# A change to a kernel

A Trainium2 kernel in Tile for eight cores. Each change is traced through the code before it is run; then its result is given, and at the end why.

## The inputs

From the reference program:

~~~python
kernel_name = 'mk_seq_postln_d1_jaxref_r4_92fd38'
_drawn_inputs = setup_float32
def setup_float32(seed: int=0):
    np.random.seed(seed)
    _w = jnp.asarray
    def _L0_attn_setup():
        import jax, jax.numpy as jnp
        import numpy as np
        EMBED_DIM = 256
        PROJ_DIM = 64
        key = jax.random.key(0)
        kx, kq, kk = jax.random.split(key, 3)
        x = jax.random.normal(kx, (8, 1024, EMBED_DIM), dtype=jnp.float32)
        scale = 1.0 / PROJ_DIM ** 0.5
        q_proj = jax.random.normal(kq, (EMBED_DIM, PROJ_DIM), dtype=jnp.float32) * scale
        k_proj = jax.random.normal(kk, (EMBED_DIM, PROJ_DIM), dtype=jnp.float32) * scale
        return {'x': x, 'q_proj': q_proj, 'k_proj': k_proj}
    _L0_attn_in = _L0_attn_setup()
    def _L0_ffn_setup():
        import jax, jax.numpy as jnp
        import numpy as np
        B, S, D, H, E, F, K = (2, 256, 256, 16, 8, 1024, 2)
        EPS = 1e-05
        def _layernorm(x, g, b):
            mu = jnp.mean(x, axis=-1, keepdims=True)
            var = jnp.mean(jnp.square(x - mu), axis=-1, keepdims=True)
            return (x - mu) * jax.lax.rsqrt(var + EPS) * g + b
        key = jax.random.key(0)
        ks = jax.random.split(key, 12)
        w = lambda k, shape: jax.random.normal(k, shape, dtype=jnp.float32) * 0.02
        return {'x': jax.random.normal(ks[0], (B, S, D), dtype=jnp.float32), 'ln1_g': jnp.ones((D,), jnp.float32), 'ln1_b': jnp.zeros((D,), jnp.float32), 'ln2_g': jnp.ones((D,), jnp.float32), 'ln2_b': jnp.zeros((D,), jnp.float32), 'Wq': w(ks[1], (D, D)), 'Wk': w(ks[2], (D, D)), 'Wv': w(ks[3], (D, D)), 'Wo': w(ks[4], (D, D)), 'Wg': w(ks[5], (D, E)), 'W1': w(ks[6], (E, D, F)), 'b1': jnp.zeros((E, F), jnp.float32), 'W2': w(ks[7], (E, F, D)), 'b2': jnp.zeros((E, D), jnp.float32)}
    _L0_ffn_in = _L0_ffn_setup()
    _d = {'L0_attn_x': _L0_attn_in['x'], 'L0_attn_q_proj': _L0_attn_in['q_proj'], 'L0_attn_k_proj': _L0_attn_in['k_proj'], 'L0_ffn_ln1_g': _L0_ffn_in['ln1_g'], 'L0_ffn_ln1_b': _L0_ffn_in['ln1_b'], 'L0_ffn_ln2_g': _L0_ffn_in['ln2_g'], 'L0_ffn_ln2_b': _L0_ffn_in['ln2_b'], 'L0_ffn_Wq': _L0_ffn_in['Wq'], 'L0_ffn_Wk': _L0_ffn_in['Wk'], 'L0_ffn_Wv': _L0_ffn_in['Wv'], 'L0_ffn_Wo': _L0_ffn_in['Wo'], 'L0_ffn_Wg': _L0_ffn_in['Wg'], 'L0_ffn_W1': _L0_ffn_in['W1'], 'L0_ffn_b1': _L0_ffn_in['b1'], 'L0_ffn_W2': _L0_ffn_in['W2'], 'L0_ffn_b2': _L0_ffn_in['b2']}
    _x0 = _d['L0_attn_x']
    _d['L0_attn_x'] = jax.random.normal(jax.random.fold_in(jax.random.key(0), 1), (1, 4096, 256), dtype=_x0.dtype)
    del _x0
    return _d
def setup_float32(seed=0):
    import zlib
    import numpy as np
    out = dict(_drawn_inputs(seed))
    spreads = {'L0_ffn_ln1_g': (1.0, 0.6),
     'L0_ffn_ln1_b': (0.0, 0.8),
     'L0_ffn_ln2_g': (1.0, 0.6),
     'L0_ffn_ln2_b': (0.0, 0.409),
     'L0_ffn_b1': (0.0, 0.618),
     'L0_ffn_b2': (0.0, 0.1)}
    factors = {'L0_ffn_Wq': 8.0, 'L0_ffn_Wk': 8.0}
    for name, (base, spread) in spreads.items():
        noise = np.random.default_rng([zlib.crc32(name.encode()), seed]).standard_normal(out[name].shape)
        drawn = base * np.exp(spread * noise) if base else spread * noise
        out[name] = jnp.asarray(drawn.astype(out[name].dtype))
    for name, factor in factors.items():
        out[name] = (out[name] * factor).astype(out[name].dtype)
    return out
def setup_inputs():
    return {k: jnp.asarray(v).astype(jnp.bfloat16) for k, v in setup_float32(0).items()}
~~~

## The kernel

This version passes the check below.

~~~python
import concourse.bass as bass
import concourse.tile as tile
from concourse import mybir
from concourse.masks import make_identity
BF = mybir.dt.bfloat16
F32 = mybir.dt.float32
U32 = mybir.dt.uint32
ACT = mybir.ActivationFunctionType
ALU = mybir.AluOpType
AX = mybir.AxisListType
GROUPS = [list(range(8))]
EPS = 1e-5
NB = 4
NE = 8
def input_shard_spec():
    return {"L0_attn_x": (None, ("core_a", "core_b", "hbm"), None)}
def kernel(tc, ins, outs):
    nc = tc.nc
    out = outs[0]
    x = ins["L0_attn_x"]
    from contextlib import ExitStack
    with ExitStack() as es:
        const = es.enter_context(tc.sbuf_pool(name="const", bufs=1))
        work = es.enter_context(tc.sbuf_pool(name="work", bufs=2))
        one = es.enter_context(tc.sbuf_pool(name="one", bufs=1))
        pro_cm = tc.sbuf_pool(name="pro", bufs=1)
        pro = pro_cm.__enter__()
        pacc = es.enter_context(tc.psum_pool(name="pacc", bufs=1))
        pms = es.enter_context(tc.psum_pool(name="pms", bufs=1))
        psc_cm = tc.psum_pool(name="psc", bufs=2)
        psc = psc_cm.__enter__()
        nc.scalar.preload_act_table_set("natural_log_exp_and_others")
        def score_tile(shape, dt=F32):
            return psc.tile(shape, dt, name="score", tag="score", padded_shape=None) if False else psc.tile(shape, dt, name="score", tag="score")
        def misc_tile(shape, dt=F32):
            return pms.tile(shape, dt, name="misc", tag="misc")
        ident = const.tile([128, 128], BF, name="ident")
        make_identity(nc, ident[:])
        xs = pro.tile([128, 4, 256], BF, name="xs")
        nc.sync.dma_start(out=xs[:], in_=x[0, :, :].rearrange("(p t) d -> p t d", t=4))
        wqk = pro.tile([128, 2, 2, 64], BF, name="wqk")
        nc.sync.dma_start(out=wqk[:, 0], in_=ins["L0_attn_k_proj"][:, :].rearrange("(c p) e -> p c e", p=128))
        nc.sync.dma_start(out=wqk[:, 1], in_=ins["L0_attn_q_proj"][:, :].rearrange("(c p) e -> p c e", p=128))
        wraw = pro.tile([128, 2, 2, 256], BF, name="wraw")
        nc.scalar.dma_start(out=wraw[:, 0], in_=ins["L0_ffn_Wq"][:, :].rearrange("(c p) e -> p c e", p=128))
        nc.scalar.dma_start(out=wraw[:, 1], in_=ins["L0_ffn_Wk"][:, :].rearrange("(c p) e -> p c e", p=128))
        rows = const.tile([72, 128], BF, name="rows")
        nc.sync.dma_start(out=rows[0:64, :], in_=ins["L0_ffn_b1"][:, :].rearrange("e (c p) -> (e c) p", p=128))
        for n, nm in enumerate(["ln1_g", "ln1_b", "ln2_g", "ln2_b"]):
            nc.sync.dma_start(out=rows[64 + 2 * n : 66 + 2 * n, :], in_=ins["L0_ffn_" + nm][:].rearrange("(c p) -> c p", p=128))
        wv = const.tile([128, 2, 256], BF, name="wv")
        nc.sync.dma_start(out=wv[:], in_=ins["L0_ffn_Wv"][:, :].rearrange("(c p) e -> p c e", p=128))
        wo = const.tile([128, 4, 256], BF, name="wo")
        nc.gpsimd.memset(wo[:], 0.0)
        for j in range(4):
            nc.sync.dma_start(
                out=wo[32 * j : 32 * j + 16, :, :], in_=ins["L0_ffn_Wo"][:, :].rearrange("(g j e) d -> j e g d", g=4, j=4)[j]
            )
        wg = const.tile([128, 2, 8], BF, name="wg")
        nc.sync.dma_start(out=wg[:], in_=ins["L0_ffn_Wg"][:, :].rearrange("(c p) e -> p c e", p=128))
        b2 = const.tile([8, 256], BF, name="b2")
        nc.sync.dma_start(out=b2[:], in_=ins["L0_ffn_b2"][:, :])
        w1 = const.tile([128, 8, 2, 1024], BF, name="w1")
        w2 = const.tile([128, 8, 8, 256], BF, name="w2")
        bones = const.tile([128, 4, 32], BF, name="bones")
        nc.vector.memset(bones[:], 0.0)
        for j in range(4):
            nc.vector.memset(bones[32 * j : 32 * j + 32, j, 16:17], 1.0)
        selc = const.tile([128, 4], BF, name="selc")
        for j in range(4):
            nc.vector.tensor_copy(selc[:, j : j + 1], ident[:, 32 * j + 16 : 32 * j + 17])
        onesc = const.tile([128, 1], BF, name="onesc")
        nc.vector.memset(onesc[:], 1.0)
        eps2 = const.tile([128, 1], F32, name="eps2")
        nc.vector.memset(eps2[:], EPS * EPS)
        epsb = const.tile([128, 1], F32, name="epsb")
        nc.vector.memset(epsb[:], EPS)
        kpad = const.tile([128, 2, 2, 4, 4, 32], BF, name="kpad")
        nc.vector.memset(kpad[:], 0.0)
        iota8 = const.tile([128, 8], F32, name="iota8")
        for e in range(NE):
            nc.vector.memset(iota8[:, e : e + 1], float(e))
        order = tc.manual_schedule(engines={mybir.EngineType.PE, mybir.EngineType.Activation})
        order.__enter__()
        def warm(n):
            p = misc_tile([128, 512])
            for _ in range(n):
                nc.tensor.matmul(p[:], lhsT=ident[:], rhs=kpad[:, 0, 0].rearrange("p g j e -> p (g j e)"), start=True, stop=True)
        xT = pro.tile([128, 2, 4, 128], BF, name="xT", tag="xT")
        for c in range(2):
            pt = score_tile([128, 4, 128], BF)
            for t in range(4):
                nc.tensor.transpose(pt[:, t, :], xs[:, t, c * 128 : c * 128 + 128], ident[:])
            if c == 0:
                nc.vector.tensor_copy(xT[:, 0], pt[:])
            else:
                nc.scalar.copy(xT[:, 1], pt[:])
        pk = misc_tile([128, 4, 64])
        for t in range(4):
            for c in range(2):
                nc.tensor.matmul(pk[:, t, :], lhsT=xT[:, c, t, :], rhs=wqk[:, 0, c, :], start=c == 0, stop=c == 1)
        kp = pro.tile([128, 4, 64], BF, name="kp", tag="kp")
        nc.scalar.activation(kp[:], pk[:], ACT.Exp)
        pq = score_tile([64, 512])
        for c in range(2):
            nc.tensor.matmul(pq[:], lhsT=wqk[:, 1, c, :], rhs=xT[:, c].rearrange("p t k -> p (t k)"), start=c == 0, stop=c == 1)
        pkv = score_tile([64, 256])
        for t in range(4):
            nc.tensor.matmul(pkv[:], lhsT=kp[:, t, :], rhs=xs[:, t, :], start=t == 0, stop=t == 3)
        kvp = pro.tile([64, 256], BF, name="kvp")
        nc.vector.tensor_copy(kvp[:], pkv[:])
        kva = pro.tile([64, 8, 256], BF, name="kva")
        with tc.collective(replica_groups=GROUPS, shared_outs=[kva[:]], sems=1) as cc:
            cc.remote_dma_broadcast_einops(kva[:], kvp[:], remote_sem=cc.sems[0], repeat="R p f -> S p R f")
            cc.wait_inc(cc.sems[0], 16, acquire=[kva[:]])
        qp = pro.tile([64, 512], BF, name="qp")
        nc.scalar.activation(qp[:], pq[:], ACT.Exp)
        for n in range(2):
            nc.vector.tensor_copy(
                kpad[:, n, :, :, :, 0:16], wraw[:, n].rearrange("p c (g j e) -> p c g j e", g=4, j=4)
            )
        vecs = const.tile([128, 72], F32, name="vecs")
        pv = misc_tile([128, 72], BF)
        nc.tensor.transpose(pv[:], rows[:], ident[0:72, 0:72])
        nc.vector.tensor_copy(vecs[:], pv[:])
        b1v = vecs[:, 0:64]
        pcm = misc_tile([128, 4])
        nc.tensor.matmul(pcm[:, 0:1], lhsT=bones[:].rearrange("p a b -> p (a b)"), rhs=onesc[:], start=True, stop=True)
        cm = const.tile([128, 1], F32, name="cm")
        nc.vector.tensor_scalar(cm[:], pcm[:, 0:1], 1.0 / 32, None, op0=ALU.mult)
        ncm = const.tile([128, 1], F32, name="ncm")
        nc.vector.tensor_scalar(ncm[:], pcm[:, 0:1], -1.0 / 32, None, op0=ALU.mult)
        pz = misc_tile([128, 4])
        for t in range(4):
            nc.tensor.matmul(pz[:, t : t + 1], lhsT=qp[:, t * 128 : t * 128 + 128], rhs=onesc[0:64, :], start=True, stop=True, skip_group_check=True)
        zr = const.tile([128, 4], F32, name="zr")
        nc.vector.tensor_scalar(zr[:], pz[:], 1e-8, None, op0=ALU.add)
        nc.vector.reciprocal(zr[:], zr[:])
        pks = misc_tile([64, 256])
        for r in range(8):
            nc.tensor.matmul(pks[:], lhsT=ident[0:64, 0:64], rhs=kva[:, r, :], start=r == 0, stop=r == 7)
        kvs = pro.tile([64, 256], BF, name="kvs")
        nc.vector.tensor_copy(kvs[:], pks[:])
        y = const.tile([128, 4, 256], F32, name="y")
        mv = const.tile([128, 4, 2], F32, name="mv")
        r2 = const.tile([128, 4], F32, name="r2")
        nmr = const.tile([128, 4], F32, name="nmr")
        pns = []
        for u in range(2):
            pn = score_tile([128, 2, 256])
            pns.append(pn)
            for v in range(2):
                t = 2 * u + v
                nc.tensor.matmul(pn[:, v, :], lhsT=qp[:, t * 128 : t * 128 + 128], rhs=kvs[:], start=True, stop=True, skip_group_check=True)
        warm(7)
        hx = pro.tile([128, 4, 256], BF, name="hx")
        hT = const.tile([128, 2, 512], BF, name="hT")
        x1 = y
        for u in range(2):
            for t in (2 * u, 2 * u + 1):
                nc.vector.scalar_tensor_tensor(y[:, t, :], pns[u][:, t - 2 * u, :], zr[:, t : t + 1], xs[:, t, :], op0=ALU.mult, op1=ALU.add)
                st = work.tile([128, 6], F32, name="st")
                nc.vector.bn_stats(st[:], y[:, t, :])
                nc.vector.bn_aggr(mv[:, t, :], st[:])
            sl = slice(2 * u, 2 * u + 2)
            nc.scalar.activation(r2[:, sl], mv[:, sl, 1], ACT.Ln, scale=1.0 + EPS, bias=eps2[:])
            nc.scalar.activation(r2[:, sl], r2[:, sl], ACT.Exp, scale=-0.5)
            if u == 0:
                nc.vector.scalar_tensor_tensor(nmr[:, sl], mv[:, sl, 0], -1.0, r2[:, sl], op0=ALU.mult, op1=ALU.mult)
            for t in (2 * u, 2 * u + 1):
                if u == 0:
                    nc.scalar.activation(hx[:, t, :], y[:, t, :], ACT.Identity, scale=r2[:, t : t + 1], bias=nmr[:, t : t + 1])
                else:
                    nc.vector.tensor_scalar(hx[:, t, :], y[:, t, :], mv[:, t, 0:1], r2[:, t : t + 1], op0=ALU.subtract, op1=ALU.mult)
        for u in range(2):
            ph = score_tile([128, 2, 2, 128], BF)
            for v in range(2):
                for c in range(2):
                    nc.tensor.transpose(ph[:, c, v, :], hx[:, 2 * u + v, c * 128 : c * 128 + 128], ident[:])
            for c in range(2):
                dst = hT[:, c, u * 256 : u * 256 + 256]
                src = ph[:, c].rearrange("p t k -> p (t k)")
                if u == 0:
                    nc.scalar.activation(dst, src, ACT.Identity, scale=vecs[:, 64 + c : 65 + c], bias=vecs[:, 66 + c : 67 + c])
                else:
                    nc.vector.tensor_scalar(dst, src, vecs[:, 64 + c : 65 + c], vecs[:, 66 + c : 67 + c], op0=ALU.mult, op1=ALU.add)
        hall = const.tile([128, 8, 2, 512], BF, name="hall")
        with tc.collective(replica_groups=GROUPS, shared_outs=[hall[:]], sems=1) as cc:
            cc.remote_dma_broadcast_einops(hall[:], hT[:], remote_sem=cc.sems[0], repeat="R p c f -> S p R c f")
            cc.wait_inc(cc.sems[0], 16, acquire=[hall[:]])
        def rstd(dst, var):
            nc.scalar.activation(dst, var, ACT.Ln, bias=epsb[:])
            nc.scalar.activation(dst, dst, ACT.Exp, scale=-0.5)
        KT = const.tile([128, 4, 4096], BF, name="KT")
        V = const.tile([128, 32, 16, 17], BF, name="V")
        nc.gpsimd.memset(V[:, :, :, 16:17], 1.0)
        QT = const.tile([128, 4, 512], BF, name="QT")
        bones2 = bones[:].rearrange("p a b -> p (a b)")
        pid = nc.tensor.partition_id()
        def own(c, o, n):
            return hT[:, c, o : o + n]
        def k_one(s, src, g):
            p = misc_tile([128, 512])
            for c in range(2):
                nc.tensor.matmul(p[:], lhsT=kpad[:, 1, c, g].rearrange("p j e -> p (j e)"), rhs=src(c, 0, 512), start=c == 0, stop=c == 1)
            nc.vector.tensor_scalar(KT[:, g, s * 512 : s * 512 + 512], p[:], cm[:], None, op0=ALU.add)
        def v_proj(s, src, tiles=None):
            for t2 in range(2):
                p = (tiles or misc_tile)([128, 2, 256])
                for u in range(2):
                    t = 2 * t2 + u
                    for c in range(2):
                        nc.tensor.matmul(p[:, u, :], lhsT=src(c, t * 128, 128), rhs=wv[:, c, :], start=c == 0, stop=c == 1)
                nc.vector.tensor_copy(
                    V[:, s * 4 + 2 * t2 : s * 4 + 2 * t2 + 2, :, 0:16], p[:].rearrange("p u (h e) -> p u h e", h=16)
                )
                yield
        def kv_other(s):
            slot = (pid + s) & 7
            def src(c, o, n):
                return hall[:, bass.ds(slot, 1), c, o : o + n].rearrange("p a f -> p (a f)")
            for g in range(4):
                k_one(s, src, g)
                yield
            yield from v_proj(s, src)
        I32 = mybir.dt.int32
        def half_bits(dst, src, scale=1.0):
            nc.vector.tensor_scalar(dst.bitcast(I32), src.bitcast(I32), 0.5, 532487669.0, op0=ALU.mult, op1=ALU.add)
        def q_mm(q, g):
            for c in range(2):
                nc.tensor.matmul(q, lhsT=kpad[:, 0, c, g].rearrange("p j e -> p (j e)"), rhs=hT[:, c, :], start=c == 0, stop=c == 1)
        def k_mm(p, g):
            for c in range(2):
                nc.tensor.matmul(p, lhsT=kpad[:, 1, c, g].rearrange("p j e -> p (j e)"), rhs=hT[:, c, :], start=c == 0, stop=c == 1)
        def v_mm(p, t2):
            for u in range(2):
                t = 2 * t2 + u
                for c in range(2):
                    nc.tensor.matmul(
                        p[:, u * 256 : u * 256 + 256], lhsT=hT[:, c, t * 128 : t * 128 + 128], rhs=wv[:, c, :],
                        start=c == 0, stop=c == 1, skip_group_check=True,
                    )
        def q_shift(g, sq, base, p2):
            nc.tensor.matmul(p2, lhsT=bones2, rhs=sq, start=True, stop=True)
            nq = one.tile([128, 512], F32, name="nq", tag="nq")
            half_bits(nq[:], p2)
            nc.vector.scalar_tensor_tensor(QT[:, g, :], nq[:], kap[:, g : g + 1], base, op0=ALU.mult, op1=ALU.add)
        def qk_own(g):
            k_one(0, own, g)
            yield
            q = misc_tile([128, 512])
            q_mm(q[:], g)
            nc.vector.tensor_copy(QT[:, g, :], q[:])
            sq = one.tile([128, 512], BF, name="sq", tag="sq")
            nc.vector.tensor_tensor(sq[:], QT[:, g, :], QT[:, g, :], op=ALU.mult)
            yield
            p2 = misc_tile([128, 512])
            q_shift(g, sq[:], QT[:, g, :], p2[:])
            yield
        pk64 = misc_tile([128, 4, 64])
        for g in range(4):
            for c in range(2):
                nc.tensor.matmul(
                    pk64[:, g, :], lhsT=kpad[:, 1, c, g].rearrange("p j e -> p (j e)"), rhs=hT[:, c, 0:64],
                    start=c == 0, stop=c == 1, skip_group_check=True,
                )
        sk64 = pro.tile([128, 4, 64], BF, name="sk64", tag="kp")
        nc.scalar.activation(sk64[:], pk64[:], ACT.Square)
        sa = score_tile([128, 3, 512])
        k_mm(sa[:, 0], 0)
        k_mm(sa[:, 1], 1)
        v_mm(sa[:, 2], 0)
        sb = score_tile([128, 3, 512])
        q_mm(sb[:, 0], 0)
        q_mm(sb[:, 1], 1)
        v_mm(sb[:, 2], 1)
        pkn = misc_tile([128, 4, 64])
        nc.tensor.matmul(pkn[:], lhsT=bones2, rhs=sk64[:], start=True, stop=True)
        kap = const.tile([128, 4], F32, name="kap")
        nc.vector.tensor_reduce(kap[:], pkn[:], axis=AX.X, op=ALU.add)
        half_bits(kap[:], kap[:])
        nc.vector.tensor_scalar(kap[:], kap[:], ncm[:], 2.75 / (1024.0**0.5), op0=ALU.mult, op1=ALU.mult)
        sqs = pro.tile([128, 2, 512], BF, name="sqs", tag="xT")
        for g in range(2):
            nc.scalar.activation(KT[:, g, 0:512], sa[:, g], ACT.Identity, bias=cm[:])
            nc.scalar.activation(sqs[:, g], sb[:, g], ACT.Square)
            q_shift(g, sqs[:, g], sb[:, g], (pacc.tile([128, 512], F32, name="acc", tag="acc") if g == 0 else misc_tile([128, 512]))[:])
        for t2, big in ((0, sa), (1, sb)):
            nc.scalar.copy(V[:, 2 * t2 : 2 * t2 + 2, :, 0:16], big[:, 2].rearrange("p (u h e) -> p u h e", u=2, h=16))
        nc.vector.tensor_copy(w1[0:1, :, 0, 0], hall[0:1, :, 0, 0])
        nc.vector.tensor_copy(w2[0:1, :, 0, 0], hall[0:1, :, 0, 0])
        for e in range(NE):
            nc.sync.dma_start(out=w1[:, e], in_=ins["L0_ffn_W1"][e].rearrange("(c p) f -> p c f", p=128))
        for e in range(NE):
            nc.sync.dma_start(out=w2[:, e], in_=ins["L0_ffn_W2"][e].rearrange("(c p) d -> p c d", p=128))
        r1 = const.tile([128, 4], F32, name="r1")
        def finish_x1():
            rstd(r1[:], mv[:, :, 1])
            for t in range(4):
                nc.vector.tensor_scalar(x1[:, t, :], y[:, t, :], mv[:, t, 0:1], r1[:, t : t + 1], op0=ALU.subtract, op1=ALU.mult)
            yield
        pro_cm.__exit__(None, None, None)
        ptp = es.enter_context(tc.sbuf_pool(name="ptp", bufs=4, reuse_waits="tile"))
        part = const.tile([128, 4, 512], F32, name="part")
        fin = const.tile([128, 4, 256], BF, name="fin")
        xx = const.tile([128, 4, 256], F32, name="xx")
        evs = [hall[:].rearrange("p r c f -> p (r c f)")[:, b * 2048 : b * 2048 + 2048].rearrange("p (r f) -> p r f", r=8) for b in range(NB)]
        acc = pacc.tile([128, 512], F32, name="acc", tag="acc")
        nc.vector.memset(acc[:], 0.0)
        state = {}
        tail = [False]
        spare = []
        def bank(shape, dt=F32):
            return (spare[0].tile(shape, dt, name="tb", tag="tb") if tail[0] else misc_tile(shape, dt))[:]
        def ln_stats(src):
            st = work.tile([128, 6], F32, name="st")
            nc.vector.bn_stats(st[:], src)
            m2 = work.tile([128, 2], F32, name="m2")
            nc.vector.bn_aggr(m2[:], st[:])
            return m2
        def ln_apply(dst, src, m2):
            rr = work.tile([128, 1], F32, name="rr")
            rstd(rr[:], m2[:, 1:2])
            nc.vector.tensor_scalar(dst, src, m2[:, 0:1], rr[:], op0=ALU.subtract, op1=ALU.mult)
        hp_ = {}
        def chain(b):
            cb = state[b]
            if not tail[0]:
                yield
            pl = bank([128, 16])
            for g in range(4):
                nc.tensor.matmul(pl[:, 4 * g : 4 * g + 4], lhsT=cb[:, g, :], rhs=selc[:], start=True, stop=True, skip_group_check=True)
            rl = work.tile([128, 16], F32, name="rl")
            nc.vector.reciprocal(rl[:], pl)
            rw = one.tile([128, 16, 32], BF, name="rw", tag="sq")
            nc.vector.tensor_copy(rw[:], rl[:].unsqueeze(2).to_broadcast([128, 16, 32]))
            yield
            pb = bank([128, 4, 128])
            for g in range(4):
                nc.tensor.matmul(
                    pb[:, g, :], lhsT=rw[:, 4 * g : 4 * g + 4, :].rearrange("p j e -> p (j e)"), rhs=ident[:], start=True, stop=True,
                    skip_group_check=True,
                )
            cT = work.tile([128, 512], BF, name="cT")
            nc.vector.tensor_tensor(cT[:].rearrange("p (g q) -> p g q", g=4), cb[:], pb, op=ALU.mult)
            yield
            po = bank([128, 256])
            for g in range(4):
                nc.tensor.matmul(po, lhsT=cT[:, g * 128 : g * 128 + 128], rhs=wo[:, g, :], start=g == 0, stop=g == 3)
            x2 = work.tile([128, 256], F32, name="x2")
            nc.vector.tensor_tensor(x2[:], po, x1[:, b, :], op=ALU.add)
            m2 = ln_stats(x2[:])
            yield
            mh = work.tile([128, 256], BF, name="mh")
            ln_apply(mh[:], x2[:], m2)
            yield
            pT = bank([128, 2, 128], BF)
            for c in range(2):
                nc.tensor.transpose(pT[:, c, :], mh[:, c * 128 : c * 128 + 128], ident[:])
            mT = work.tile([128, 2, 128], BF, name="mT")
            for c in range(2):
                nc.vector.tensor_scalar(mT[:, c, :], pT[:, c, :], vecs[:, 68 + c : 69 + c], vecs[:, 70 + c : 71 + c], op0=ALU.mult, op1=ALU.add)
            nc.vector.tensor_tensor(xx[:, b, :], x2[:], x1[:, b, :], op=ALU.add)
            state[b] = mT
            yield
            pr = bank([128, 8])
            for c in range(2):
                nc.tensor.matmul(pr, lhsT=mT[:, c, :], rhs=wg[:, c, :], start=c == 0, stop=c == 1)
            lg = work.tile([128, 8], F32, name="lg")
            nc.vector.tensor_copy(lg[:], pr)
            m8 = work.tile([128, 8], F32, name="m8")
            nc.vector.max(m8[:], lg[:])
            i8 = work.tile([128, 8], U32, name="i8")
            nc.vector.max_index(i8[:], m8[:], lg[:])
            fi = work.tile([128, 2], F32, name="fi")
            nc.vector.tensor_copy(fi[:], i8[:, 0:2])
            d2 = work.tile([128, 1], F32, name="d2")
            nc.vector.tensor_tensor(d2[:], m8[:, 1:2], m8[:, 0:1], op=ALU.subtract)
            yield
            e2 = work.tile([128, 1], F32, name="e2")
            nc.scalar.activation(e2[:], d2[:], ACT.Exp)
            route[b] = (fi, e2)
            yield
        route = {}
        def route_weights(b):
            fi, e2 = route[b]
            wt = work.tile([128, 2], F32, name="wt")
            nc.vector.tensor_scalar(wt[:, 0:1], e2[:], 1.0, None, op0=ALU.add)
            nc.vector.reciprocal(wt[:, 0:1], wt[:, 0:1])
            nc.vector.tensor_tensor(wt[:, 1:2], wt[:, 0:1], e2[:], op=ALU.mult)
            w8 = work.tile([128, 8], F32, name="w8")
            t8 = work.tile([128, 8], F32, name="t8")
            nc.vector.tensor_scalar(w8[:], iota8[:], fi[:, 0:1], wt[:, 0:1], op0=ALU.is_equal, op1=ALU.mult)
            nc.vector.tensor_scalar(t8[:], iota8[:], fi[:, 1:2], wt[:, 1:2], op0=ALU.is_equal, op1=ALU.mult)
            nc.vector.tensor_tensor(w8[:], w8[:], t8[:], op=ALU.add)
            w8b = work.tile([128, 8], BF, name="w8b")
            nc.vector.tensor_copy(w8b[:], w8[:])
            return w8, w8b
        def moe_a(b):
            mT = state[b]
            hp = one.tile([128, 64, 128], BF, name="hp")
            def gelu(o, n, src=None):
                dst = hp[:, o : o + n].rearrange("p f t -> p (f t)")
                nc.scalar.activation(dst, dst if src is None else src.rearrange("p f t -> p (f t)"), ACT.Gelu_apprx_tanh)
            late = []
            for k, o in enumerate(range(0, 64, 4)):
                direct = tail[0] and k % 2 == 1
                pu = bank([128, 4, 128])
                for u in range(4):
                    e, fc = divmod(o + u, 8)
                    for c in range(2):
                        nc.tensor.matmul(
                            pu[:, u, :], lhsT=w1[:, e, c, fc * 128 : fc * 128 + 128], rhs=mT[:, c, :], start=c == 0, stop=c == 1 and not direct,
                            skip_group_check=True,
                        )
                    if direct:
                        nc.tensor.matmul(
                            pu[:, u, :], lhsT=rows[0:64, :], rhs=ident[0:64, o + u : o + u + 1].to_broadcast([64, 128]),
                            start=False, stop=True, skip_group_check=True,
                        )
                if not direct:
                    nc.vector.tensor_tensor(
                        hp[:, o : o + 4, :], pu, b1v[:, o : o + 4].unsqueeze(2).to_broadcast([128, 4, 128]), op=ALU.add
                    )
                if tail[0]:
                    late.append((o, pu if direct else None))
                    if direct:
                        for lo, lp in late:
                            gelu(lo, 4, lp)
                        late = []
                if k == 4:
                    w8, w8b = route_weights(b)
                yield
            pw = bank([8, 128], BF)
            nc.tensor.transpose(pw, w8b[:], ident[:])
            wT = work.tile([8, 128], BF, name="wT")
            nc.vector.tensor_copy(wT[:], pw)
            state[b] = (w8, wT, hp)
            yield
        def moe_gelu(b):
            w8, wT, hp = state[b]
            if not tail[0]:
                for q in range(4):
                    sl = hp[:, 16 * q : 16 * q + 16].rearrange("p f t -> p (f t)")
                    nc.scalar.activation(sl, sl, ACT.Gelu_apprx_tanh)
            nc.scalar.preload_act_table_set("natural_log_exp_and_others")
        def moe_b(b):
            w8, wT, hp = state[b]
            pd = bank([128, 256])
            nc.tensor.matmul(pd, lhsT=wT[:], rhs=b2[:], start=True, stop=True)
            mo = work.tile([128, 256], F32, name="mo")
            nc.vector.tensor_tensor(mo[:], pd, xx[:, b, :], op=ALU.add)
            yield
            for e in range(NE):
                pd = bank([128, 256])
                for fc in range(8):
                    nc.tensor.matmul(pd, lhsT=hp[:, e * 8 + fc, :], rhs=w2[:, e, fc, :], start=fc == 0, stop=fc == 7)
                    if fc == 3:
                        yield
                nc.vector.scalar_tensor_tensor(mo[:], pd, w8[:, e : e + 1], mo[:], op0=ALU.mult, op1=ALU.add)
                yield
            m2 = ln_stats(mo[:])
            if not tail[0]:
                yield
            ln_apply(fin[:, b, :], mo[:], m2)
            gather(b)
            yield
        def gather(b):
            every = evs[b]
            with tc.collective(replica_groups=GROUPS, shared_outs=[every], sems=1) as cc:
                cc.remote_dma_broadcast_einops(every, fin[:, b, :], remote_sem=cc.sems[0], repeat="R p f -> S p R f")
                cc.wait_inc(cc.sems[0], 16, acquire=[every])
            nc.sync.dma_start(out=out[0].rearrange("(r p t) d -> t p r d", r=8, t=4)[b], in_=every)
        def run(gen, n=None):
            k = 0
            for _ in gen:
                k += 1
                if n is not None and k >= n:
                    return False
            return True
        units0 = [(0, g, kt, j) for g in range(4) for kt in range(4) for j in range(4)]
        units1 = [(1, b, kt, j) for b in range(NB) for kt in range(4, 32) for j in range(4)]
        chunks = [us[i : i + 3] for us in (units0, units1) for i in range(0, len(us), 3)]
        pend = []
        done = []
        filler = []
        kvgen = [None] + [kv_other(s) for s in range(1, 8)]
        kvdone = [True] + [False] * 7
        def need_kv(s):
            if not kvdone[s]:
                run(kvgen[s])
                kvdone[s] = True
        started = set()
        def emit_av(us, PT):
            ph_, b = us[0][1][0:2]
            last = us[-1][1][2:4] == (3 if ph_ == 0 else 31, 3)
            def av(i, kt, j, hd, o, n):
                key = (ph_, b, j)
                nc.tensor.matmul(
                    acc[32 * j : 32 * j + 17, o : o + n],
                    lhsT=V[:, kt, hd, :],
                    rhs=PT[:, i * 512 + o : i * 512 + o + n],
                    start=key not in started,
                    stop=False,
                    skip_group_check=True,
                    tile_position=(0, 32 * j),
                )
                started.add(key)
            if ph_ == 0:
                for i, (_, _, kt, j) in us:
                    av(i, kt, j, 4 * b + j, 0, 512)
                if last:
                    nc.vector.tensor_copy(part[:, b, :], acc[:])
            else:
                for g in range(4):
                    for i, (_, _, kt, j) in us:
                        av(i, kt, j, 4 * g + j, g * 128, 128)
                if last:
                    cb = work.tile([128, 4, 128], BF, name="cb")
                    nc.vector.tensor_tensor(
                        cb[:], acc[:].rearrange("p (g q) -> p g q", g=4), part[:, :, b * 128 : b * 128 + 128], op=ALU.add
                    )
                    state[b] = cb
                    done.append(b)
            return last
        qkq = [qk_own(2), qk_own(3), finish_x1()]
        burst = 0
        def fill():
            nonlocal burst
            if not filler:
                return
            kind, g_ = filler[0]
            if side and len(filler) <= 3:
                return
            if kind == "f":
                moe_gelu(g_)
                filler.pop(0)
                burst = 2
            elif run(g_, 1):
                filler.pop(0)
        def kv_step():
            for s in range(1, 8):
                if not kvdone[s]:
                    kvdone[s] = run(kvgen[s], 1)
                    return
        side = []
        for ci, ch in enumerate(chunks):
            for (ph_, b, kt, j) in ch:
                if ph_ == 1:
                    need_kv(kt // 4)
                elif b > 1:
                    while len(qkq) > 3 - b + 1:
                        run(qkq.pop(0))
            ps = score_tile([128, 1536])
            if ch[0][0] == 0:
                for i, (_, g, kt, j) in enumerate(ch):
                    nc.tensor.matmul(
                        ps[:, i * 512 : i * 512 + 512],
                        lhsT=KT[32 * j : 32 * j + 32, g, kt * 128 : kt * 128 + 128],
                        rhs=QT[32 * j : 32 * j + 32, g, :],
                        start=True,
                        stop=True,
                        tile_position=(32 * j, 0),
                    )
            else:
                for g in range(4):
                    for i, (_, b, kt, j) in enumerate(ch):
                        nc.tensor.matmul(
                            ps[:, i * 512 + g * 128 : i * 512 + g * 128 + 128],
                            lhsT=KT[32 * j : 32 * j + 32, g, kt * 128 : kt * 128 + 128],
                            rhs=QT[32 * j : 32 * j + 32, g, b * 128 : b * 128 + 128],
                            start=True,
                            stop=True,
                            tile_position=(32 * j, 0),
                        )
            n = 512 * len(ch)
            PT = ptp.tile([128, 1536], BF, name="PT")
            nc.scalar.activation(PT[:, 0:n], ps[:, 0:n], ACT.Exp, scale=0.25)
            subs = []
            for i, u in enumerate(ch):
                if subs and subs[-1][-1][1][0:2] == u[0:2]:
                    subs[-1].append((i, u))
                else:
                    subs.append([(i, u)])
            pend.append([(us, PT) for us in subs])
            stop = False
            while len(pend) > 2 and not stop:
                stop = emit_av(*pend[0].pop(0))
                if not pend[0]:
                    pend.pop(0)
            while done:
                b = done.pop(0)
                side.append(chain(b))
                filler += [("g", moe_a(b)), ("f", b), ("g", moe_b(b))]
            if qkq:
                if run(qkq[0], 1):
                    qkq.pop(0)
            elif not all(kvdone):
                kv_step()
            elif burst:
                burst -= 1
                if burst == 0:
                    for _ in range(8):
                        fill()
            else:
                if side and run(side[0], 1):
                    side.pop(0)
                fill()
        while pend:
            for sub in pend.pop(0):
                emit_av(*sub)
        for kind, g_ in filler:
            if kind == "f":
                moe_gelu(g_)
            else:
                run(g_)
        psc_cm.__exit__(None, None, None)
        tail[0] = True
        spare.append(es.enter_context(tc.psum_pool(name="ptl", bufs=6)))
        while done:
            b = done.pop(0)
            for _ in chain(b):
                warm(4)
            run(moe_a(b))
            moe_gelu(b)
            run(moe_b(b))
        order.__exit__(None, None, None)
~~~

## The check

Each version is built for the chip and then run in the instruction-level simulator with its race detector on. The run must end, and the outputs must be finite and agree with the reference within bounds. A version can fail by a data race, a semaphore race, a deadlock, NaN or inf, wrong values, a read of memory that it has not written, or a refusal by the build. The simulator fills memory that was never written with NaN and refuses most reads of bytes that still belong to an earlier tile. Tile gives a tile its slot at its first write; tiles of one tag take their slots in the order in which the code first writes them, while other ready work may be reordered; a deadlock over slots is found when the kernel is built.

## Change 1, to the kernel above

~~~diff
--- before.py
+++ after.py
@@ -12,6 +12,8 @@
 EPS = 1e-5
 NB = 4
 NE = 8
+SUM_LO = 1e-28
+SUM_HI = 1e30
 def input_shard_spec():
     return {"L0_attn_x": (None, ("core_a", "core_b", "hbm"), None)}
 def kernel(tc, ins, outs):
@@ -31,7 +33,8 @@
         psc = psc_cm.__enter__()
         nc.scalar.preload_act_table_set("natural_log_exp_and_others")
         def score_tile(shape, dt=F32):
-            return psc.tile(shape, dt, name="score", tag="score", padded_shape=None) if False else psc.tile(shape, dt, name="score", tag="score")
+            return (ptl[0] if ptl else psc).tile(shape, dt, name="score", tag="score")
+        ptl = []
         def misc_tile(shape, dt=F32):
             return pms.tile(shape, dt, name="misc", tag="misc")
         ident = const.tile([128, 128], BF, name="ident")
@@ -44,7 +47,8 @@
         wraw = pro.tile([128, 2, 2, 256], BF, name="wraw")
         nc.scalar.dma_start(out=wraw[:, 0], in_=ins["L0_ffn_Wq"][:, :].rearrange("(c p) e -> p c e", p=128))
         nc.scalar.dma_start(out=wraw[:, 1], in_=ins["L0_ffn_Wk"][:, :].rearrange("(c p) e -> p c e", p=128))
-        rows = const.tile([72, 128], BF, name="rows")
+        rows = const.tile([128, 128], BF, name="rows")
+        nc.vector.memset(rows[64:128, :], 0.0)
         nc.sync.dma_start(out=rows[0:64, :], in_=ins["L0_ffn_b1"][:, :].rearrange("e (c p) -> (e c) p", p=128))
         for n, nm in enumerate(["ln1_g", "ln1_b", "ln2_g", "ln2_b"]):
             nc.sync.dma_start(out=rows[64 + 2 * n : 66 + 2 * n, :], in_=ins["L0_ffn_" + nm][:].rearrange("(c p) -> c p", p=128))
@@ -121,7 +125,7 @@
             )
         vecs = const.tile([128, 72], F32, name="vecs")
         pv = misc_tile([128, 72], BF)
-        nc.tensor.transpose(pv[:], rows[:], ident[0:72, 0:72])
+        nc.tensor.transpose(pv[:], rows[0:72, :], ident[0:72, 0:72])
         nc.vector.tensor_copy(vecs[:], pv[:])
         b1v = vecs[:, 0:64]
         pcm = misc_tile([128, 4])
@@ -301,6 +305,7 @@
             yield
         pro_cm.__exit__(None, None, None)
         ptp = es.enter_context(tc.sbuf_pool(name="ptp", bufs=4, reuse_waits="tile"))
+        fb = es.enter_context(tc.sbuf_pool(name="fb", bufs=1))
         part = const.tile([128, 4, 512], F32, name="part")
         fin = const.tile([128, 4, 256], BF, name="fin")
         xx = const.tile([128, 4, 256], F32, name="xx")
@@ -309,9 +314,8 @@
         nc.vector.memset(acc[:], 0.0)
         state = {}
         tail = [False]
-        spare = []
         def bank(shape, dt=F32):
-            return (spare[0].tile(shape, dt, name="tb", tag="tb") if tail[0] else misc_tile(shape, dt))[:]
+            return (score_tile(shape, dt) if tail[0] else misc_tile(shape, dt))[:]
         def ln_stats(src):
             st = work.tile([128, 6], F32, name="st")
             nc.vector.bn_stats(st[:], src)
@@ -323,8 +327,81 @@
             rstd(rr[:], m2[:, 1:2])
             nc.vector.tensor_scalar(dst, src, m2[:, 0:1], rr[:], op0=ALU.subtract, op1=ALU.mult)
         hp_ = {}
-        def chain(b):
-            cb = state[b]
+        bad = const.tile([1, NB], I32, name="bad")
+        def one_row(cb, j, sl):
+            nc.vector.memset(cb[:], 0.0)
+            nc.vector.tensor_copy(cb[32 * j : 32 * j + 32], QT[32 * j : 32 * j + 32, :, sl])
+        def shift_to_max(b, cb):
+            sl = slice(b * 128, b * 128 + 128)
+            pq = score_tile([128, 4, 128])
+            for g in range(4):
+                for c in range(2):
+                    nc.tensor.matmul(
+                        pq[:, g, :], lhsT=kpad[:, 0, c, g].rearrange("p j e -> p (j e)"), rhs=hT[:, c, sl],
+                        start=c == 0, stop=c == 1, skip_group_check=True,
+                    )
+            nc.vector.tensor_copy(QT[:, :, sl], pq[:])
+            mx = work.tile([128, 16], F32, name="mx")
+            nc.vector.memset(mx[:], -3.0e38)
+            for j in range(4):
+                one_row(cb, j, sl)
+                with tc.For_i(0, 8, 1) as seg:
+                    for g in range(4):
+                        hd = 4 * g + j
+                        ps = score_tile([128, 512])
+                        nc.tensor.matmul(ps[:], lhsT=cb[:, g, :], rhs=KT[:, g, bass.ds(seg * 512, 512)], start=True, stop=True)
+                        t1 = work.tile([128, 1], F32, name="t1")
+                        nc.vector.tensor_reduce(t1[:], ps[:], axis=AX.X, op=ALU.max)
+                        nc.vector.tensor_tensor(mx[:, hd : hd + 1], mx[:, hd : hd + 1], t1[:], op=ALU.max)
+            nm = fb.tile([128, 4, 4, 32], BF, name="nm", tag="p")
+            nc.vector.memset(nm[:], 0.0)
+            nc.vector.tensor_scalar(nm[:, :, :, 16], mx[:].rearrange("p (g j) -> p g j", g=4), -1.0, None, op0=ALU.mult)
+            pt = score_tile([128, 4, 128], BF)
+            for g in range(4):
+                nc.tensor.transpose(pt[:, g, :], nm[:, g].rearrange("p j e -> p (j e)"), ident[:])
+            nc.vector.tensor_tensor(QT[:, :, sl], QT[:, :, sl], pt[:], op=ALU.add)
+        def attend_again(b, cb):
+            shift_to_max(b, cb)
+            sl = slice(b * 128, b * 128 + 128)
+            tot = fb.tile([128, 4, 128], F32, name="tot", tag="a")
+            nc.vector.memset(tot[:], 0.0)
+            for j in (3, 2, 1, 0):
+                one_row(cb, j, sl)
+                with tc.For_i(0, 32, 1) as kt:
+                    ps = score_tile([128, 512])
+                    for g in range(4):
+                        nc.tensor.matmul(
+                            ps[:, g * 128 : g * 128 + 128], lhsT=KT[:, g, bass.ds(kt * 128, 128)],
+                            rhs=cb[:, g, :], start=True, stop=True, skip_group_check=True,
+                        )
+                    P = fb.tile([128, 512], BF, name="P", tag="p")
+                    nc.scalar.activation(P[:], ps[:], ACT.Exp, scale=0.25)
+                    po = score_tile([128, 4, 128])
+                    for g in range(4):
+                        nc.tensor.matmul(
+                            po[0:17, g, :], lhsT=V[:, bass.ds(kt, 1), 4 * g + j, :].rearrange("p a e -> p (a e)"),
+                            rhs=P[:, g * 128 : g * 128 + 128], start=True, stop=True, skip_group_check=True,
+                        )
+                    nc.vector.tensor_tensor(tot[0:17], tot[0:17], po[0:17], op=ALU.add)
+                if j:
+                    nc.vector.tensor_copy(tot[32 * j : 32 * j + 17], tot[0:17])
+                    nc.vector.memset(tot[0:17], 0.0)
+            nc.vector.tensor_copy(cb[:], tot[:])
+        def norm_again(cb, rw):
+            pl = score_tile([128, 16])
+            for g in range(4):
+                nc.tensor.matmul(pl[:, 4 * g : 4 * g + 4], lhsT=cb[:, g, :], rhs=selc[:], start=True, stop=True, skip_group_check=True)
+            rl = work.tile([128, 16], F32, name="rl")
+            nc.vector.reciprocal(rl[:], pl[:])
+            nc.vector.tensor_copy(rw[:], rl[:].unsqueeze(2).to_broadcast([128, 16, 32]))
+        def guard(b, rw):
+            v = nc.values_load(bad[0:1, b : b + 1], min_val=0, max_val=1)
+            with tc.If(v > 0):
+                attend_again(b, cbs[b])
+                norm_again(cbs[b], rw)
+        cbs = {}
+        def chain(b, redo=False):
+            cb = cbs[b]
             if not tail[0]:
                 yield
             pl = bank([128, 16])
@@ -334,7 +411,24 @@
             nc.vector.reciprocal(rl[:], pl)
             rw = one.tile([128, 16, 32], BF, name="rw", tag="sq")
             nc.vector.tensor_copy(rw[:], rl[:].unsqueeze(2).to_broadcast([128, 16, 32]))
-            yield
+            if not redo:
+                ok = work.tile([128, 16], F32, name="ok")
+                nc.vector.tensor_scalar(ok[:], pl, SUM_LO, None, op0=ALU.is_ge)
+                nc.vector.scalar_tensor_tensor(ok[:], pl, SUM_HI, ok[:], op0=ALU.is_le, op1=ALU.mult)
+                okc = work.tile([128, 1], F32, name="okc")
+                nc.vector.tensor_reduce(okc[:], ok[:], axis=AX.X, op=ALU.add)
+                okb = work.tile([128, 1], BF, name="okb")
+                nc.vector.tensor_copy(okb[:], okc[:])
+            yield
+            if not redo:
+                pf = bank([1, 1])
+                nc.tensor.matmul(pf, lhsT=okb[:], rhs=onesc[:], start=True, stop=True)
+                nc.vector.tensor_scalar(bad[:, b : b + 1], pf, 2047.5, None, op0=ALU.is_lt)
+                if not tail[0]:
+                    yield
+                    yield
+                    guard(b, rw)
+                    yield
             pb = bank([128, 4, 128])
             for g in range(4):
                 nc.tensor.matmul(
@@ -404,7 +498,7 @@
                 nc.scalar.activation(dst, dst if src is None else src.rearrange("p f t -> p (f t)"), ACT.Gelu_apprx_tanh)
             late = []
             for k, o in enumerate(range(0, 64, 4)):
-                direct = tail[0] and k % 2 == 1
+                direct = tail[0] and k % 3 == 2
                 pu = bank([128, 4, 128])
                 for u in range(4):
                     e, fc = divmod(o + u, 8)
@@ -415,7 +509,7 @@
                         )
                     if direct:
                         nc.tensor.matmul(
-                            pu[:, u, :], lhsT=rows[0:64, :], rhs=ident[0:64, o + u : o + u + 1].to_broadcast([64, 128]),
+                            pu[:, u, :], lhsT=rows[:], rhs=ident[:, o + u : o + u + 1].to_broadcast([128, 128]),
                             start=False, stop=True, skip_group_check=True,
                         )
                 if not direct:
@@ -424,7 +518,7 @@
                     )
                 if tail[0]:
                     late.append((o, pu if direct else None))
-                    if direct:
+                    if len(late) > 1 or k == 15:
                         for lo, lp in late:
                             gelu(lo, 4, lp)
                         late = []
@@ -463,7 +557,8 @@
             if not tail[0]:
                 yield
             ln_apply(fin[:, b, :], mo[:], m2)
-            gather(b)
+            if not tail[0]:
+                gather(b)
             yield
         def gather(b):
             every = evs[b]
@@ -520,7 +615,7 @@
                     nc.vector.tensor_tensor(
                         cb[:], acc[:].rearrange("p (g q) -> p g q", g=4), part[:, :, b * 128 : b * 128 + 128], op=ALU.add
                     )
-                    state[b] = cb
+                    cbs[b] = cb
                     done.append(b)
             return last
         qkq = [qk_own(2), qk_own(3), finish_x1()]
@@ -616,12 +711,20 @@
                 run(g_)
         psc_cm.__exit__(None, None, None)
         tail[0] = True
-        spare.append(es.enter_context(tc.psum_pool(name="ptl", bufs=6)))
-        while done:
-            b = done.pop(0)
-            for _ in chain(b):
+        ptl.append(es.enter_context(tc.psum_pool(name="ptl", bufs=6)))
+        b = done.pop(0)
+        for k, _ in enumerate(chain(b)):
+            if k < 4:
                 warm(4)
+        run(moe_a(b))
+        moe_gelu(b)
+        run(moe_b(b))
+        v = nc.values_load(bad[0:1, b : b + 1], min_val=0, max_val=1)
+        with tc.If(v > 0):
+            attend_again(b, cbs[b])
+            run(chain(b, True))
             run(moe_a(b))
             moe_gelu(b)
             run(moe_b(b))
         order.__exit__(None, None, None)
+        gather(b)
~~~

### Trace

1. Hunks in order.
 - Constants `SUM_LO`, `SUM_HI`.
 - `score_tile` uses `ptl[0]` once the tail pool exists.
 - `rows` becomes 128 partitions, zeroed from 64. The transpose reads `rows[0:72, :]`.
 - Pool `fb` is new: tags "p" and "a", bufs=1.
 - `bank` takes `score_tile` in the tail and `misc_tile` otherwise.
 - `bad`, the redo helpers and `guard` are new. `chain` gains range checks, a `pf` bank and yields.
 - The tail of `moe_a` is direct on `k % 3 == 2`, with K=128 and a new `late` flush rule.
 - `moe_b` gathers only outside the tail. `cbs` replaces `state` for `cb`.
 - The tail runs once, then a conditional redo, then `gather(b)` after the schedule closes.

2. `rows`. The memset covers partitions 64..127 and the DMAs then write 64..71 and 0..63, so all 128 are written. The direct matmul gives `rows[o+u, p]`, because `ident[:, o+u]` is one-hot and o+u is at most 63. The values are unchanged.

3. Does SBUF still hold everything? Tiles padded to 32 bytes are summed per partition.
 - `const`: w1 and w2 65536, KT 32768, V 17408, hall 16384, part 8192, the four 4096-byte tiles kpad, y, QT, xx 16384, wo, hT, fin 6144, wv 1024, b2 512, ident, rows, bones 768, vecs 288, and fifteen 32-byte tiles with `bad` 480. Total 165888.
 - `one`: 2048 + 1024 + 16384 = 19456.
 - `work`: 5856 + 224 new (ok 64, okc 32, okb 32, mx 64, t1 32) = 6080, times 2 = 12160.
 - `ptp` 12288 + `fb` 3072 = 15360. That equals the released `pro`: 2048+512+2048+2048+512+512+4096+1024+512+2048 = 15360.
 - Sum 212864. The Trainium skill's SBUF page gives about 208 KiB usable, or 212992. It fits by 128 bytes on this count.

4. The range check. Each `okc` is 16 when all heads are in range, 128 × 16 = 2048, exact in bf16 operands and fp32 PSUM. `is_lt 2047.5` gives 0 when good. `okb` and `onesc` are both bf16 [128, 1], and `pf` is one fp32 element. The operands are legal.

5. Redo helpers. `tot[0:17]` plus `po[0:17]` takes one SBUF and one PSUM input. `nm` and `P` share a 1 KiB slot, and `nm` is last read by the transposes before `P`. In `guard`'s redo each `ps` and `po` has at most 2 KiB in a 3-bank slot, and two are live at most, against bufs=2. No fault is seen here.

6. Tail. Pairs (0,1)…(14,15) are flushed. A direct `pu` waits at most one k for its Gelu, against six slots. `fin` is written before the last `gather(b)`. Sound.

7. `chain` has more yields, and steps of `chain` interleave with steps of `moe_b`. Both use tag "misc" in `pms`, bufs=1. `moe_b` holds an unfinished `pd` across `if fc == 3: yield`. Can `chain` take a misc tile at such a point? The loop must be counted by hand.
 - Phase 1 chunks c cover units 3c..3c+2. Block 0 ends with unit 111 in c=37, block 1 with unit 223 in c=74.
 - `while len(pend) > 2` emits chunk c at c+2, so `done` gets 0 in iteration 39 and 1 in iteration 76. By 39, `need_kv` has finished every slot and `qkq` is empty.

8. Yields. The old non-tail `chain` has 8 (start, rw, cT, x2, mh, mT, d2, e2), so it ends on call 9. The new one adds two before `guard` and one after, 11 in all, so it ends on call 12. `moe_a` has 16 + 1 yields, 18 calls. `moe_b` has 1 + 16 + 1 + 1 = 19, 20 calls. In `moe_b`, calls 2, 4, …, 16 stop with `pd` half accumulated; calls 3, 5, …, 17 stop after its read.

9. The earlier version, to test the count.
 - chain(0) runs at 39..47. `if side and len(filler) <= 3: return` holds `fill` until `side` empties, so moe_a(0) runs at 47..64.
 - "f" falls at 65, and the burst ends at 67 with 8 calls of moe_b(0).
 - Calls 9 onward start at 68, so iteration 76 makes call 17.
 - chain(1) makes call 1 at 76 (only a yield) and call 2 at 77, where it takes `pl`. Expert 7's `pd` has then been read, and no later call of moe_b(0) takes a bank. The overlap is just avoided.

10. The new version.
 - chain(0) runs at 39..50, moe_a(0) at 50..67, "f" at 68, `burst` drops to 1 at 69, and iteration 70 makes eight calls.
 - Call 9 is at 71, call 13 at 75, call 14 at 76.
 - In iteration 76, `done` appends chain(1) and three filler entries. `filler` has 4, so `fill` is not held back. chain(1) makes its bare first yield, then call 14 writes expert 6's `pd` for fc 0..3 and stops at the yield.
 - In iteration 77, `side[0]` runs before `fill()`. It reaches `pl = bank([128, 16])`, whose first write is a TensorE matmul into the single misc slot. Expert 6's fc 4..7 and its `scalar_tensor_tensor` come only in call 15, after it.

11. Can anything reorder this? `tc.manual_schedule(engines={PE, Activation})` keeps TensorE in written order. The `pl` matmul needs the slot; the slot is free only after `pd` is read; that read needs fc 4..7, which stand behind `pl` on TensorE. `tail[0]` is False here, so `bank` cannot use another pool. This is a cycle over a slot, present whichever way the `If` would go.

12. Remaining places. chain(2) meets moe_b(1) later and cannot undo the first cycle. The nested `For_i` inside `tc.If` depends on builder code not printed and carries no weight.

13. Weighing. The space margin is thin but closes, and the new operands are legal. The cycle of step 10 follows from printed counts, and the same count explains why the earlier version escaped. The forecast is a deadlock over the misc slot, likely found when the kernel is built, at chain(1)'s `pl` behind expert 6's half-done `pd`.

Verdict before the run: it deadlocks (chance of passing: 7 in 100).

### Result

The version was refused by the build.

~~~text
ValueError: Not enough space for pool "pro" with 15 kb per partition, max_allocated=0 in MemoryType.SB. There was 14.96875 kb per partition left
Pool allocated at kernel.py:35
~~~

## Trying a fix

The message gives `pro` 15 kb, or 15360 bytes, and 14.96875 kb left, or 15328: 32 short. Step 3's totals for `const`, `one` and `work` sum to 197504, so the real ceiling is 212832, 160 bytes below the 212992 it assumed. The change added 480 bytes: `bad` 32, and 224 of new `work` tiles times bufs=2. The earlier version had 448 spare. At least 32 must leave these pools, which also serves `ptp` plus `fb`, again 15360. `mx` and `ok` need one buffer each; in `one` they save 128. Shrinking `pro` alone would leave the later pair short. Steps 8 to 11 also hold: with three more yields, `chain(1)` writes `pl` behind expert 6's half-done `pd`. `moe_b` must not pause inside an expert while `side` is nonempty.

~~~diff
--- before.py
+++ after.py
@@ -342,5 +342,5 @@
                     )
             nc.vector.tensor_copy(QT[:, :, sl], pq[:])
-            mx = work.tile([128, 16], F32, name="mx")
+            mx = one.tile([128, 16], F32, name="mx")
             nc.vector.memset(mx[:], -3.0e38)
             for j in range(4):
@@ -413,5 +413,5 @@
             nc.vector.tensor_copy(rw[:], rl[:].unsqueeze(2).to_broadcast([128, 16, 32]))
             if not redo:
-                ok = work.tile([128, 16], F32, name="ok")
+                ok = one.tile([128, 16], F32, name="ok")
                 nc.vector.tensor_scalar(ok[:], pl, SUM_LO, None, op0=ALU.is_ge)
                 nc.vector.scalar_tensor_tensor(ok[:], pl, SUM_HI, ok[:], op0=ALU.is_le, op1=ALU.mult)
@@ -550,5 +550,5 @@
                 for fc in range(8):
                     nc.tensor.matmul(pd, lhsT=hp[:, e * 8 + fc, :], rhs=w2[:, e, fc, :], start=fc == 0, stop=fc == 7)
-                    if fc == 3:
+                    if fc == 3 and not side:
                         yield
                 nc.vector.scalar_tensor_tensor(mo[:], pd, w8[:, e : e + 1], mo[:], op0=ALU.mult, op1=ALU.add)
~~~

The space left becomes 15456 bytes against 15360, for `pro` and later for `ptp` plus `fb`. A half `pd` left while `side` was empty is finished by the `fill()` that follows the new chain's bare first call, since `filler` then holds four entries; later experts run whole. Neither moved tile outlives its use before the next one is written. The remaining risk is the untried `tc.If` with nested `For_i` inside the manual schedule, which no printed result has exercised. Chance of passing: 66 in 100.

The patched version passed the check.

The run confirms that the space closes and that the build, with the `tc.If` and nested `For_i`, is accepted. It does not test the `moe_b` hunk alone, so the deadlock stays traced only; the patched version was not run on a chip. The patch cures the shortage. `mx` and `ok` give up a second buffer, and `moe_b` its pause inside an expert while `side` is nonempty. "must not pause" overstates: finishing the expert before stepping `side` would also do.

## Why change 1 failed

A pool needs its full size in what the pools around it leave, and in this kernel each tag costs its padded bytes times the pool's `bufs`. That follows from how pools are laid out, so the pool named in the refusal need not be the one that grew. Before the change the five new tags and `bad` did not exist, and the pools closed with 448 bytes to spare; the 480 new bytes exceed that by 32. Moving a tag to a pool with one buffer asks for less memory, so the shortage itself is gone.

On a chip. The build refuses this version, so no program exists and nothing reaches a chip.

The trace in hindsight. Step 3 went wrong: "It fits by 128 bytes on this count". Its tile sums recount correctly: `const` 165888, `one` 19456, `work` 12160, `pro` 15360, total 212864.

What it took unchecked was the limit. The Trainium skill's SBUF page gives the usable size as about 208 KiB, and the step used 212992 as exact. What takes the missing 160 bytes is not shown. The printed code showed 480 new bytes in `const` and `work` and a margin smaller than the approximation in the limit. That was reason to leave the step open. Step 13 repeats the error with "The space margin is thin but closes", so the verdict named a deadlock and missed the fault that the build reported.

The deadlock of steps 10 and 11 recounts as written: the `pl` of chain(1) falls in iteration 77, behind expert 6's half-done `pd` in the single misc slot. It is likely a second fault, but no run showed it: the refusal came first, and the patched version mended both places at once.

To carry over. When a change adds tiles to a pool and the summed margin is a few hundred bytes, treat the approximate 208 KiB figure as no proof of fit. Count each added tag times its `bufs`; an earlier version that built proves only that its own total fits.
